# A change to a kernel

A Trainium2 kernel in raw Bass for eight cores. Each change is traced through the code before it is run; then its result is given, and at the end why.

## The inputs

From the reference program:

~~~python
kernel_name = 'mk_cond_resid_d2_seqx_r2_cf0125'
_drawn_inputs = setup_inputs
def setup_inputs(seed: int=0):
    np.random.seed(seed)
    _w = jnp.asarray
    def _rec_inputs():
        import jax
        import jax.numpy as jnp
        _rk = jax.random.key(seed)
        x = -7.109e-05 + 0.9999 * jax.random.normal(jax.random.fold_in(_rk, 1), (128, 128, 1024), jnp.float32)
        _lenS = 128 - jax.random.randint(jax.random.fold_in(_rk, 7), (128,), 0, max(1, 128 // 4) + 1, jnp.int32)
        _lenS2 = 128 - jax.random.randint(jax.random.fold_in(_rk, 8), (128,), 0, max(1, 128 // 4) + 1, jnp.int32)
        itok_B_0_7 = jax.random.randint(jax.random.fold_in(_rk, 11), (128,), 0, 8, jnp.int32)
        itok_B_0_6 = jax.random.randint(jax.random.fold_in(_rk, 12), (128,), 0, 7, jnp.int32)
        return (x, itok_B_0_7, itok_B_0_6)
    x, itok_B_0_7, itok_B_0_6 = _rec_inputs()
    def _L0_cond_setup():
        import jax, jax.numpy as jnp
        import numpy as np
        B, C, D, T, N_SUBJECTS = (128, 128, 128, 1024, 8)
        key = jax.random.key(seed)
        kx, ks, kw = jax.random.split(key, 3)
        x = jax.random.normal(kx, (B, C, T), dtype=jnp.float32)
        subjects = jax.random.randint(ks, (B,), 0, N_SUBJECTS, dtype=jnp.int64)
        weights = jax.random.normal(kw, (N_SUBJECTS, C, D), dtype=jnp.float32) * (1.0 / C ** 0.5)
        return {'x': x, 'subjects': subjects, 'weights': weights}
    _L0_cond_all = _L0_cond_setup()
    _L0_cond_in = {k: v for k, v in _L0_cond_all.items() if k in ('weights',)}
    del _L0_cond_all
    def _L1_cond_setup():
        import jax, jax.numpy as jnp
        import numpy as np
        B, T, D_IN, D_OUT = (16, 1024, 1024, 1024)
        N_ADAPTERS, RANK = (8, 16)
        key = jax.random.key(seed)
        k_x, k_w, k_a, k_b, k_s, k_idx = jax.random.split(key, 6)
        x = jax.random.normal(k_x, (B, T, D_IN), dtype=jnp.float32)
        W = jax.random.normal(k_w, (D_OUT, D_IN), dtype=jnp.float32) * (1.0 / np.sqrt(D_IN))
        A = jax.random.normal(k_a, (N_ADAPTERS, RANK, D_IN), dtype=jnp.float32) * 0.02
        Bm = jax.random.normal(k_b, (N_ADAPTERS, D_OUT, RANK), dtype=jnp.float32) * 0.02
        scalings = jnp.ones((N_ADAPTERS,), dtype=jnp.float32)
        adapter_idx = jax.random.randint(k_idx, (B,), 0, N_ADAPTERS, dtype=jnp.int32)
        return {'x': x, 'W': W, 'A': A, 'Bm': Bm, 'scalings': scalings, 'adapter_idx': adapter_idx}
    _L1_cond_all = _L1_cond_setup()
    _L1_cond_in = {k: v for k, v in _L1_cond_all.items() if k in ('W', 'A', 'Bm', 'scalings')}
    del _L1_cond_all
    return {'x': x, 'itok_B_0_7': itok_B_0_7, 'itok_B_0_6': itok_B_0_6, 'L0_cond_weights': _L0_cond_in['weights'], 'L1_cond_W': _L1_cond_in['W'], 'L1_cond_A': _L1_cond_in['A'], 'L1_cond_Bm': _L1_cond_in['Bm'], 'L1_cond_scalings': _L1_cond_in['scalings']}
def setup_inputs(seed=0):
    import zlib
    import numpy as np
    out = dict(_drawn_inputs(seed))
    spreads = {'L1_cond_scalings': (1.0, 0.2)}
    factors = {}
    for name, (base, spread) in spreads.items():
        noise = np.random.default_rng([zlib.crc32(name.encode()), seed]).standard_normal(out[name].shape)
        drawn = base * np.exp(spread * noise) if base else spread * noise
        out[name] = jnp.asarray(drawn.astype(out[name].dtype))
    for name, factor in factors.items():
        out[name] = (out[name] * factor).astype(out[name].dtype)
    return out
~~~

## The kernel

This version passes the check below. Parts that the changes do not touch are left out, as marked.

~~~python
from contextlib import ExitStack
import concourse.bass as bass
from concourse import mybir
ALU = mybir.AluOpType
ACT = mybir.ActivationFunctionType
F32 = mybir.dt.float32
F32R = mybir.dt.float32r
I32 = mybir.dt.int32
CORES = 8
P = 128
BANK = 512
LEFT_RING = 5
U_RING = 3
Z_RING = 2
WARM_UP = 13
# ... lines 16 to 34 stand in the diff
FIRST_BLOCKS = ["C11", "C21", "C12", "C22"]
U_BLOCKS = ["C11", "C22", "C21", "C12"]
SAMPLE_OF = {"C11": 0, "C12": 0, "C21": 1, "C22": 1}
HALF_OF = {"C11": 1, "C12": 0, "C21": 1, "C22": 0}
def cond_resid_kernel(nc, x, tokens, w0, wt, a_rows, b_rows, out):
    PAIRS, _, _, KH, C = x.shape
    HALF = BANK
# ... lines 42 to 44 left out
    RANK = a_rows.shape[1] // KT
    QUAD = 2 * RANK
    O = 2 * HALF
    PIECE = HALF // 2
    COPIES = P // QUAD
    SPARE = QUAD + PIECE
    AHEAD = LEFT_RING - 1
    HK = KH // 2
# ... lines 53 to 55 left out
    def turn(g):
        return g - D + 1
    def lefts(p, g):
        return g + 1 if p in FIRST_LEFTS else turn(g)
    def plain_done(g, p, name):
        return PLAIN * g + [q[:2] for q in DIRECT[g]].index((p, name)) + 1
# ... lines 62 to 65 left out
    with ExitStack() as ctx:
        def sb(name, shape, dt=F32, scope=ctx):
            return scope.enter_context(nc.sbuf_tensor(name, shape, dt))
        def sem(name):
            return ctx.enter_context(nc.semaphore(name))
        def sems(name, keys):
            return {k: sem(f"{name}_{k}") for k in keys}
        m_quad = sb("m_quad", [P, RANKED, KH, QUAD + HALF], F32R)
        m_hi = sb("m_hi", [P, len(PRODUCTS) - RANKED, KH, HALF], F32R)
        m_lo = sb("m_lo", [P, len(PRODUCTS), KH, HALF], F32R)
# ... lines 76 to 85 left out
        r_hi = sb("r_hi", [P, COPIES, QUAD], F32R)
        r_lo = sb("r_lo", [P, COPIES, QUAD], F32R)
        r_sum = sb("r_sum", [P, 2, QUAD])
# ... lines 89 to 92 left out
        with ExitStack() as prep:
            m_raw = sb("m_raw", [P, len(BLOCKS_M), KH, HALF], F32, prep)
        z_out = sb("z_out", [P, Z_RING, HALF])
        u_rest = sb("u_rest", [P, U_RING - 1, 2, HALF], F32R)
# ... lines 97 to 102 stand in the diff
        g_landed, a_landed = sem("g_landed"), sem("a_landed")
        b_landed = [sem(f"b_landed{s}") for s in range(2)]
        z_stored = [sem(f"z_stored{i}") for i in range(Z_RING)]
        z_first_stored = [sem(f"z_first_stored{i}") for i in range(Z_RING)]
        ident_ready = sem("ident_ready")
        rows_ready = sem("rows_ready")
        m_biased = sems("m_biased", ["B12", "B21"])
# ... lines 110 to 112 left out
        a_started = sem("a_started")
        first_done = sem("first_done")
# ... lines 115 to 120 left out
        c_summed = sems("c_summed", ["C12", "C21", "C22"])
        u_hi_ready = sems("u_hi_ready", U_BLOCKS)
        u_lo_ready = sems("u_lo_ready", U_BLOCKS)
        z_done = sems("z_done", U_BLOCKS)
        z_copied = sems("z_copied", U_BLOCKS)
        g_biased, g_hi_ready, g_lo_ready = sem("g_biased"), sem("g_hi_ready"), sem("g_lo_ready")
        a_differed = sem("a_differed")
        quad_hi_ready = [sem(f"quad_hi_ready{i}") for i in range(2)]
        quad_lo_ready = [sem(f"quad_lo_ready{i}") for i in range(2)]
        first_quad_hi_ready, first_quad_lo_ready = sem("first_quad_hi_ready"), sem("first_quad_lo_ready")
# ... lines 131 to 136 stand in the diff
        stack_hi_ready = [sem(f"stack_hi_ready{s}") for s in range(2)]
        stack_lo_ready = [sem(f"stack_lo_ready{s}") for s in range(2)]
        def acc_data(n):
            return acc[n][:, :, QUAD:QUAD + PIECE]
        def by_piece(ap):
            return ap.rearrange("p (b c) -> p b c", b=2)
# ... lines 143 to 149 stand in the diff
            i = PRODUCTS.index("P4" if p == "B12" else p)
            hi = m_quad[:, i, :, QUAD:QUAD + HALF] if i < RANKED else m_hi[:, i - RANKED, :, :]
            return hi, m_lo[:, i, :, :]
        def quad_columns(first, last, start):
            flat = a_raw[:, :, :].rearrange("p s (k r) -> p (s k) r", r=RANK)
            n = (last - first) * KH
# ... lines 156 to 165 stand in the diff
            return {"S1": s_sum[:, 0, :], "S2": s_sum[:, 1, :], "S3": x_block("A21"), "S4": s_sum[:, 1, :]}.get(
                LEFT[p], x_block(LEFT[p]) if LEFT[p] in BLOCKS_X else None)
        def m_block(name, h):
            return m_raw[:, BLOCKS_M.index(name), h * HK:(h + 1) * HK, :]
# ... lines 170 to 176 stand in the diff
        TABLE_SUM = {"P5": "T1", "P6": "T2", "P7": "T3", "P4": "T4"}
        TABLE_OF = {"B11": "P1", "B21": "P2", "B12": "B12", "B22": "P3"}
        def wait_over(eng, name):
# ... lines 180 to 182 left out
            eng.wait_ge(t_ready["T4" if name == "B22" else "T2"], 2)
        def u_index(name, g):
            return u_seq.index((g, name))
        def u_part(name, g, part):
            m = u_index(name, g)
# ... lines 188 to 193 stand in the diff
        def z_place(m):
            if m < len(FIRST_BLOCKS):
# ... lines 196 to 205 left out
        def wait_left_free(eng, n):
            if n >= LEFT_RING:
# ... lines 208 to 210 left out
                else:
                    eng.wait_ge(first_done, plain_done(g, p, {"P1": "B12", "P7": "B12", "P2": "B22", "P4": "B22"}[p]))
        def wait_table_source(eng, p, h):
            if p in TABLE_SUM:
                eng.wait_ge(t_ready[TABLE_SUM[p]], h + 1)
            elif TABLE_SOURCE[p] in m_biased:
                eng.wait_ge(m_biased[TABLE_SOURCE[p]], pieces(p)[h][1])
            else:
                eng.wait_ge(m_landed[TABLE_SOURCE[p]][h], 16)
        def wait_u_free(eng, name, g):
            i = u_index(name, g)
            if i >= U_RING:
                before_g, before = u_seq[i - U_RING]
                eng.wait_ge(z_done[before], before_g + 1)
            if U_RING < i < 2 * U_RING:
                wait_over(eng, ("B11", "B12")[i - U_RING - 1])
        block = ctx.enter_context(nc.Block())
        @block.sync
        def _(sp):
            def load_x(name, g):
                if g:
                    p = {"A11": "P1", "A12": "P2", "A21": "P7", "A22": "P4"}[name]
                    sp.wait_ge(left_hi_ready[p], g)
                    sp.wait_ge(left_lo_ready[p], g)
                    if g > D:
                        sp.wait_ge(sum_ready[{"A11": "S3", "A12": "S4", "A21": "S3", "A22": "S1"}[name]], turn(g - 1))
                sp.dma_start(x_block(name), x[g, BLOCKS_X.index(name)].rearrange("p k c -> p (k c)")).then_inc(x_landed[name], 16)
            def load_m(name, h):
                i, j = int(name[1]) - 1, int(name[2]) - 1
                a, b = PIECES[name][h]
                sp.dma_start(m_piece(name, h), wt[i, j, a // HK, :, a % HK * HALF:(a % HK + b - a) * HALF].rearrange("p (k c) -> p k c", k=b - a))\
                  .then_inc(m_landed[name][h], 16)
            def store_z(name, g):
                m = u_index(name, g)
                sp.wait_ge(z_copied[name], g + 1)
                sp.dma_start(out[2 * g + SAMPLE_OF[name], :, HALF_OF[name] * HALF:(HALF_OF[name] + 1) * HALF],
                             z_place(m)).then_inc((z_first_stored if m < len(FIRST_BLOCKS) else z_stored)[m % Z_RING], 16)
            load_x("A11", 0)
# ... lines 249 to 274 stand in the diff
                load_x(name, 3)
            store_z("C22", 1)
            store_z("C11", 2)
# ... lines 278 to 290 left out
        def _(pool):
# ... lines 292 to 294 left out
            def gather_a(g):
                if g:
# ... lines 297 to 307 stand in the diff
                if g:
                    pool.wait_ge(g_hi_ready, g)
# ... lines 310 to 326 left out
            def bias_m(name, h):
                pool.wait_ge(m_landed[name][h], 16)
                for k in range(*PIECES[name][h]):
                    tile = m_raw[:, BLOCKS_M.index(name), k, k * P:(k + 1) * P]
                    nc.gpsimd.tensor_tensor(tile, tile, ident[:, :], ALU.add).then_inc(m_biased[name], 1)
            def make_sum(name, g):
# ... lines 333 to 352 left out
                nc.gpsimd.tensor_tensor(to, ins[0], ins[1], op).then_inc(sum_ready[name], 1)
# ... lines 354 to 357 left out
            pool.wait_ge(rows_ready, 3)
            pool.wait_ge(ident_ready, 2)
# ... lines 360 to 369 stand in the diff
            gather_g(1)
            bias_g(1)
# ... lines 372 to 395 left out
        def _(act):
            def split_left(n):
                if n < len(seq):
                    g, p = seq[n]
                    wait_left_source(act, n)
                    wait_left_free(act, n)
                    nc.scalar.copy(left_hi[:, n % LEFT_RING, :, :].rearrange("p k c -> p (k c)"), left_source(p))\
                      .then_inc(left_hi_ready[p], 1)
            def split_table(p, parts=None):
# ... lines 405 to 411 stand in the diff
                    at = slice(*pieces(p)[i])
                    nc.scalar.copy(table(p)[0][:, at, :], m_raw[:, BLOCKS_M.index(TABLE_SOURCE[p]), at, :]).then_inc(table_hi[p], 1)
            def save_p1(g):
                act.wait_ge(product_done["P1"], turn(g))
                if g > D:
                    act.wait_ge(u_lo_ready["C21"], g)
                else:
                    wait_over(act, "B12")
                nc.scalar.copy(by_piece(chain[:, 0, :]), acc_data("c")).then_inc(p1_saved, 1)
            def split_u(name, g):
                if g < D:
# ... lines 423 to 428 stand in the diff
                    source = acc_data("c")
                else:
                    act.wait_ge(c_summed[name], turn(g))
                    source = by_piece(chain[:, {"C21": 0, "C12": 1, "C22": 2}[name], :])
                wait_u_free(act, name, g)
                nc.scalar.copy(by_piece(u_part(name, g, 0)), source).then_inc(u_hi_ready[name], 1)
            def split_piece(c):
                wait_u_free(act, "C12", PAIRS - 1)
                act.wait_ge(c_summed["C12"], turn(PAIRS - 1) + c)
                nc.scalar.copy(by_piece(u_part("C12", PAIRS - 1, 0))[:, c, :], by_piece(chain[:, 1, :])[:, c, :])\
# ... lines 439 to 456 stand in the diff
                act.wait_ge(g_biased, g + 1)
                if g >= 2:
                    act.wait_ge(z_done["C12" if g - 2 >= D else "C22"], g - 1)
                nc.scalar.copy(g_now[:, g % 2, :, 0, :], g_raw[:, :, :]).then_inc(g_hi_ready, 1)
            def split_b(s, g):
                act.wait_ge(b_landed[s], 16 * (g + 1))
                if g:
                    act.wait_ge(z_done[before_last(s, g - 1)], g)
                nc.scalar.activation(b_now[:, s, :], b_raw[:, s, 0:O], ACT.Copy, scale=b_raw[:, s, O:O + 1]).then_inc(b_hi_ready[s], 1)
            def split_r(s, g):
                if s == 0:
                    if g >= D:
# ... lines 469 to 475 stand in the diff
                if g + s:
                    act.wait_ge(r_mixed[1 - s], g + s)
                nc.scalar.copy(r_hi[:, :, :], source.unsqueeze(1).to_broadcast([P, COPIES, QUAD])).then_inc(r_hi_ready[s], 1)
            def fill_stack(s, g):
                act.wait_ge(r_mixed[s], g + 1)
                if g:
                    act.wait_ge(z_done[before_last(s, g - 1)], g)
                nc.scalar.copy(stack[:, s, :], r_mix_bank(s, g)).then_inc(stack_hi_ready[s], 1)
            def copy_z(name, g):
# ... lines 485 to 490 left out
                elif m >= len(FIRST_BLOCKS):
                    act.wait_ge(z_stored[m % Z_RING], 16 * ((m - len(FIRST_BLOCKS)) // Z_RING))
# ... lines 493 to 495 left out
            act.dma_start(ids[:, :], tokens).then_inc(ids_landed, 16)
            def first_pair():
# ... lines 498 to 559 stand in the diff
                save_p1(g)
                if g > D:
# ... lines 562 to 567 stand in the diff
                copy_z("C22", g - 1)
                if g > D:
                    copy_z("C21", g - 1)
# ... lines 571 to 606 left out
        def _(dve):
            def split_left(n):
                if n < len(seq):
                    g, p = seq[n]
                    wait_left_source(dve, n)
                    wait_left_free(dve, n)
                    dve.wait_ge(left_hi_ready[p], lefts(p, g))
                    nc.vector.tensor_tensor(left_lo[:, n % LEFT_RING, :, :].rearrange("p k c -> p (k c)"), left_source(p),
                                            left_hi[:, n % LEFT_RING, :, :].rearrange("p k c -> p (k c)"), ALU.subtract)\
                      .then_inc(left_lo_ready[p], 1)
# ... lines 617 to 632 left out
            def split_table(p, h):
                wait_table_source(dve, p, h)
                dve.wait_ge(table_hi[p], h + 1)
                at = slice(*pieces(p)[h])
                hi, lo = [t[:, at, :] for t in table(p)]
                nc.vector.tensor_tensor(lo, m_raw[:, BLOCKS_M.index(TABLE_SOURCE[p]), at, :], hi, ALU.subtract).then_inc(table_lo[p], 1)
# ... lines 639 to 655 left out
            def split_u(name, g):
# ... lines 657 to 660 left out
                if g < D or name == "C11":
                    source = acc_data(DIRECT_ACCUMULATOR[g][name] if g < D else "c")
                else:
                    source = by_piece(chain[:, {"C21": 0, "C12": 1, "C22": 2}[name], :])
# ... lines 665 to 675 stand in the diff
                dve.wait_ge(g_hi_ready, g + 1)
                nc.vector.tensor_tensor(g_now[:, g % 2, :, 1, :], g_raw[:, :, :], g_now[:, g % 2, :, 0, :], ALU.subtract)\
                  .then_inc(g_lo_ready, 1)
            def split_b(s, g):
                dve.wait_ge(b_hi_ready[s], g + 1)
                low = b_now[P // 2:P, s, :]
                nc.vector.scalar_tensor_tensor(low, b_raw[P // 2:P, s, 0:O], b_raw[P // 2:P, s, O:O + 1], low, ALU.mult, ALU.subtract)\
# ... lines 683 to 697 stand in the diff
                dve.wait_ge(r_lo_ready[1], g)
# ... lines 699 to 705 stand in the diff
                dve.wait_ge(stack_hi_ready[s], g + 1)
                for q in range(1, COPIES, 2):
                    part = stack[q * QUAD:(q + 1) * QUAD, s, :]
                    nc.vector.tensor_tensor(part, r_mix_bank(s, g)[q * QUAD:(q + 1) * QUAD, :], part, ALU.subtract)\
                      .then_inc(stack_lo_ready[s], 1)
# ... lines 711 to 728 left out
            def first_pair():
                split_left(0)
# ... lines 731 to 793 stand in the diff
                split_table("P4", 0)
                split_quads(1, 2)
                split_table("P4", 1)
# ... lines 797 to 847 left out
        def _(pe):
# ... lines 849 to 860 left out
            def multiply(to, n, i, p, ranked_from, starts, made=False, before=None):
                hi, lo = table(p)
                for k in range(KH):
# ... lines 864 to 868 left out
                    for part, side in ((left_hi, hi), (left_hi, lo), (left_lo, hi)):
                        for b in range(2):
                            if k >= ranked_from and b == 0 and side is hi:
                                at = slice(0 if part is left_hi else RANK, QUAD + PIECE)
# ... lines 873 to 875 left out
                            done = mm(cols, part[:, n % LEFT_RING, k, :], rhs,
                                      start=starts and k == 0 and part is left_hi and side is hi,
                                      stop=k == KH - 1 and part is left_lo, skip_group_check=True)
                return done
# ... lines 880 to 936 stand in the diff
                    pe.wait_ge(r_lo_ready[0], g)
                if p == "P2":
                    pe.wait_ge(p1_saved, turn(g))
                if p == "P6":
                    pe.wait_ge(stack_lo_ready[1], COPIES // 2 * g)
                    pe.wait_ge(r_summed, g)
# ... lines 943 to 955 left out
                if p == "P3":
                    pe.wait_ge(c_summed["C22"], turn(g))
                    pe.wait_ge(r_part_saved, turn(g))
# ... lines 959 to 963 left out
            def mix_r(s, g):
# ... lines 965 to 983 stand in the diff
                    before_g, before = u_seq[i - 2]
                    pe.wait_ge(z_copied[before], before_g + 1)
                for c in range(pieces):
                    cols = slice(c * HALF // pieces, (c + 1) * HALF // pieces)
                    pe.wait_ge(u_hi_ready[name], g + 1 + c)
                    pe.wait_ge(u_lo_ready[name], g + 1 + c)
# ... lines 990 to 992 left out
            def add_rank(name, g):
                s, bank, h = SAMPLE_OF[name], z_bank(u_index(name, g)), HALF_OF[name]
                pe.wait_ge(stack_lo_ready[s], COPIES // 2 * (g + 1))
                pe.wait_ge(b_lo_ready[s], g + 1)
                mm(bank, stack[:, s, :], b_now[:, s, h * HALF:(h + 1) * HALF], start=False, stop=True,
                   skip_group_check=True).then_inc(z_done[name], 1)
            def open_clock():
                pe.wait_ge(ident_ready, 2)
                for _ in range(WARM_UP):
# ... lines 1002 to 1043 stand in the diff
                if g > D:
                    mix_u("C21", g - 1)
# ... lines 1046 to 1069 left out
def kernel(x, itok_B_0_7, itok_B_0_6, L0_cond_weights, L1_cond_W, L1_cond_A, L1_cond_Bm, L1_cond_scalings):
# ... lines 1071 to 1076 left out
    NB, C, T = x.shape
    NA, RANK, _ = A.shape
# ... lines 1079 to 1102 left out
~~~

## The check

Each version is built for the chip and then run in the instruction-level simulator with its race detector on. The run must end, and the outputs must be finite and agree with the reference within bounds. A version can fail by a data race, a semaphore race, a deadlock, NaN or inf, wrong values, a read of memory that it has not written, or a refusal by the build. The simulator fills memory that was never written with NaN and refuses most reads of bytes that still belong to an earlier tile. The race detector takes semaphore waits and drains, with what follows from them, as order. Queue order serves between TensorE's matmuls and transposes, except in the row-tile case below; on another engine it does not order a compute instruction's write after an earlier compute instruction's read, whatever the distance. It also counts as data races, when nothing orders them, two engines on one PSUM bank and 32-partition quadrant, reads included; two matmuls from different row tiles of one tiling mode into one bank and quadrant; and two Pool instructions in which different Q7 cores both read or both write the same 16 partitions, the cores being counted from each operand's start partition. A wait on an engine's compute instruction covers its earlier compute instructions. Most reads of SBUF or PSUM bytes last written under another tensor's name are refused, padding included.

## Change 1, to the kernel above

~~~diff
--- before.py
+++ after.py
@@ -16,19 +16,19 @@
 PITCH = 256
 BLOCKS_X = ["A11", "A12", "A21", "A22"]
 BLOCKS_M = ["B11", "B12", "B22", "B21"]
-PIECES = {"B11": [(0, 1), (1, 2), (2, 3), (3, 4)], "B21": [(0, 1), (1, 2), (2, 3), (3, 4)], "B12": [(0, 2), (2, 4)], "B22": [(0, 2), (2, 4)]}
+PIECES = {"B11": [(0, 1), (1, 2), (2, 3), (3, 4)], "B12": [(0, 1), (1, 2), (2, 3), (3, 4)], "B21": [(0, 2), (2, 4)], "B22": [(0, 2), (2, 4)]}
 PRODUCTS = ["P1", "P2", "P5", "P4", "P6", "P7", "P3"]
 RANKED = 4
 LEFT = {"P1": "A11", "P2": "A12", "P3": "S4", "P4": "A22", "P5": "S1", "P6": "S2", "P7": "S3"}
 ACCUMULATOR = {"P6": "a", "P7": "a", "P4": "a", "P5": "b", "P3": "b", "P1": "c", "P2": "c"}
 ORDER = ["P1", "P2", "P6", "P5", "P7", "P4", "P3"]
-DIRECT = [[("P1", "B11", "b"), ("P7", "B11", "c"), ("P2", "B21", "b"), ("P4", "B21", "c"),
-           ("P1", "B12", "a"), ("P2", "B22", "a"), ("P7", "B12", "b"), ("P4", "B22", "b")],
-          [("P1", "B11", "c"), ("P2", "B21", "c"), ("P7", "B11", "a"), ("P4", "B21", "a"),
+DIRECT = [[("P1", "B11", "b"), ("P7", "B11", "c"), ("P1", "B12", "a"), ("P7", "B12", "z"),
+           ("P2", "B21", "b"), ("P2", "B22", "a"), ("P4", "B21", "c"), ("P4", "B22", "z")],
+          [("P1", "B11", "b"), ("P2", "B21", "b"), ("P7", "B11", "a"), ("P4", "B21", "a"),
            ("P1", "B12", "c"), ("P2", "B22", "c"), ("P7", "B12", "b"), ("P4", "B22", "b")]]
 DIRECT_LEFTS = [["P1", "P7", "P2", "P4"], ["P1", "P2", "P7", "P4"]]
 FIRST_LEFTS = ["P1", "P2", "P7", "P4"]
-DIRECT_ACCUMULATOR = [{"C11": "b", "C21": "c", "C12": "a", "C22": "b"}, {"C11": "c", "C21": "a", "C12": "c", "C22": "b"}]
+DIRECT_ACCUMULATOR = [{"C11": "b", "C21": "c", "C12": "a", "C22": "z"}, {"C11": "b", "C21": "a", "C12": "c", "C22": "b"}]
 DIRECT_LAST = {"C11": ("P2", "B21"), "C21": ("P4", "B21"), "C12": ("P2", "B22"), "C22": ("P4", "B22")}
 D = len(DIRECT)
 PLAIN = len(DIRECT[0])
@@ -97,6 +97,7 @@
         chain = sb("chain", [P, 3, HALF])
         acc = {n: ctx.enter_context(nc.psum_tensor(f"acc_{n}", [P, 2, BANK], F32)) for n in "abc"}
         z_ps = ctx.enter_context(nc.psum_tensor("z_ps", [P, 2, BANK], F32))
+        acc["z"] = z_ps
         ids_landed = sem("ids_landed")
         m_landed = {b: [sem(f"{b}_landed{h}") for h in range(len(PIECES[b]))] for b in BLOCKS_M}
         x_landed = sems("x_landed", BLOCKS_X)
@@ -131,6 +132,7 @@
         b_hi_ready = [sem(f"b_hi_ready{s}") for s in range(2)]
         b_lo_ready = [sem(f"b_lo_ready{s}") for s in range(2)]
         r_part_saved, r_summed = sem("r_part_saved"), sem("r_summed")
+        first_r_part_saved = sem("first_r_part_saved")
         r_hi_ready = [sem(f"r_hi_ready{s}") for s in range(2)]
         r_lo_ready = [sem(f"r_lo_ready{s}") for s in range(2)]
         r_mixed = [sem(f"r_mixed{s}") for s in range(2)]
@@ -143,7 +145,9 @@
         def acc_rank(n):
             return acc[n][:, 0, 0:QUAD]
         def r_mix_bank(s, g):
-            return acc["ca"[s]][:, 0, SPARE:SPARE + P] if g else z_ps[:, s, 0:P]
+            if g < D:
+                return acc[DIRECT_ACCUMULATOR[g][("C11", "C21")[s]]][:, 0, SPARE:SPARE + P]
+            return acc["ca"[s]][:, 0, SPARE:SPARE + P]
         def before_last(s, g):
             return "C12" if s == 0 else "C21" if g >= D else "C22"
         def table(p):
@@ -156,10 +160,14 @@
             return m_quad[:, first:last, :, 0:QUAD].rearrange("p o k r -> p (o k) r"), flat[:, start * KH:start * KH + n, :]
         def quads(group, g):
             if g == 0:
-                return quad_columns(0, 4, 0)
+                return quad_columns(0, 2, 0) if group == 0 else quad_columns(3, 4, 2)
             return quad_columns(0, 3, 0) if group == 0 else quad_columns(3, 4, 3)
         def first_quads(i):
             return quad_columns(i, i + 1, 2 + i)
+        def quads_made(group, g):
+            return g + 1 if group == 0 else 1 if g == 0 else turn(g) + 1
+        def first_quads_made(i, g):
+            return g * (i + 1) + 1
         def x_block(name):
             return x_in[:, BLOCKS_X.index(name), :]
         def left_source(p):
@@ -170,7 +178,7 @@
         def m_piece(name, i):
             return m_raw[:, BLOCKS_M.index(name), slice(*PIECES[name][i]), :]
         def pieces(p):
-            return PIECES[{"P1": "B11", "P2": "B21"}.get(p, "B12")]
+            return PIECES[{"P1": "B11", "B12": "B12"}.get(p, "B22")]
         def parts_up_to(p, k):
             return [a <= k for a, _ in pieces(p)].count(True)
         TABLE_SOURCE = {"P1": "B11", "P2": "B21", "B12": "B12", "P3": "B22", "P5": "B11", "P7": "B12", "P6": "B22", "P4": "B21"}
@@ -188,6 +196,8 @@
             i = m % U_RING
             if 0 < m < U_RING:
                 return m_hi[:, PRODUCTS.index("P6") - RANKED, 2 * (m - 1) + part, :]
+            if m == U_RING:
+                return m_lo[:, PRODUCTS.index("P6"), part, :]
             return u_first[:, part, :] if i == 0 else u_rest[:, i - 1, part, :]
         def z_bank(m):
             return z_ps[:, m % 2, :] if m < len(u_seq) - 1 else acc["c"][:, 1, :]
@@ -249,26 +259,22 @@
             for h in range(4):
                 load_m("B11", h)
             load_x("A21", 0)
+            load_m("B12", 0)
+            load_m("B12", 1)
+            sp.wait_ge(a_started, 2)
+            load_m("B12", 2)
+            load_m("B12", 3)
             load_x("A12", 0)
             load_m("B21", 0)
             load_m("B21", 1)
-            sp.wait_ge(a_started, 2)
-            load_m("B21", 2)
-            load_m("B21", 3)
+            load_m("B22", 0)
+            load_m("B22", 1)
             load_x("A22", 0)
-            for name in ("B12", "B22"):
-                for h in range(2):
-                    load_m(name, h)
-            for name in ("A11", "A12", "A21", "A22"):
-                load_x(name, 1)
-            store_z("C11", 0)
-            store_z("C21", 0)
-            load_x("A11", 2)
-            load_x("A12", 2)
-            store_z("C12", 0)
-            load_x("A21", 2)
-            store_z("C22", 0)
-            load_x("A22", 2)
+            for g in (1, 2):
+                for name in ("A11", "A12", "A21", "A22"):
+                    load_x(name, g)
+            for name in FIRST_BLOCKS:
+                store_z(name, 0)
             for name in FIRST_BLOCKS[:3]:
                 store_z(name, 1)
             for name in ("A11", "A21", "A12", "A22"):
@@ -297,11 +303,13 @@
                     pool.wait_ge(quad_hi_ready[0], g)
                     pool.wait_ge(quad_lo_ready[0], g)
                     if g > D:
-                        pool.wait_ge(quad_hi_ready[1], turn(g - 1))
-                        pool.wait_ge(quad_lo_ready[1], turn(g - 1))
-                    elif g == D:
-                        pool.wait_ge(first_quad_hi_ready, 2)
-                        pool.wait_ge(first_quad_lo_ready, 2)
+                        pool.wait_ge(quad_hi_ready[1], turn(g - 1) + 1)
+                        pool.wait_ge(quad_lo_ready[1], turn(g - 1) + 1)
+                    else:
+                        pool.wait_ge(quad_hi_ready[1], 1)
+                        pool.wait_ge(quad_lo_ready[1], 1)
+                        pool.wait_ge(first_quad_hi_ready, 1 if g == 1 else 3)
+                        pool.wait_ge(first_quad_lo_ready, 1 if g == 1 else 3)
                 for s in range(2):
                     gather(a_raw[:, s, :], a_rows, 1, 2 * g + s, a_landed, a_started)
             def gather_g(g):
@@ -360,10 +368,10 @@
             gather_a(0)
             gather_g(0)
             for i in range(4):
-                bias_m("B21", i)
+                bias_m("B12", i)
+            bias_m("B21", 0)
+            bias_m("B21", 1)
             bias_g(0)
-            bias_m("B12", 0)
-            bias_m("B12", 1)
             gather_b(0, 0)
             gather_b(1, 0)
             gather_a(1)
@@ -405,7 +413,7 @@
                 if p == "P4":
                     act.wait_ge(first_done, plain_done(D - 1, "P7", "B12"))
                 if p == "P6":
-                    for m in range(1, U_RING):
+                    for m in range(1, U_RING + 1):
                         act.wait_ge(z_done[FIRST_BLOCKS[m]], 1)
                 for i in parts or range(len(pieces(p))):
                     wait_table_source(act, p, i)
@@ -423,6 +431,8 @@
                     act.wait_ge(first_done, block_done(g, name))
                     if name == "C21":
                         act.wait_ge(r_summed, g + 1)
+                    if (g, name) == (0, "C22"):
+                        act.wait_ge(first_r_part_saved, 1)
                     source = acc_data(DIRECT_ACCUMULATOR[g][name])
                 elif name == "C11":
                     act.wait_ge(product_done["P2"], turn(g))
@@ -439,18 +449,18 @@
                   .then_inc(u_hi_ready["C12"], 1)
             def split_quads(group, g):
                 if 1 <= g <= D and group == 0:
-                    act.wait_ge(first_done, PLAIN * (g - 1) + len(FIRST_LEFTS))
+                    act.wait_ge(first_done, max(plain_done(g - 1, *DIRECT_LAST[c]) for c in ("C11", "C21")))
                 elif g > D:
                     for p in (("P1", "P2", "P5"), ("P4",))[group]:
                         act.wait_ge(product_done[p], turn(g - 1))
-                if group == 0:
+                if group == 0 or g == 0:
                     act.wait_ge(a_landed, 32 * (g + 1))
                 else:
                     act.wait_ge(a_differed, turn(g))
                 cols, raw = quads(group, g)
                 nc.scalar.copy(cols[:, :, RANK:QUAD], raw).then_inc(quad_hi_ready[group], 1)
-            def split_first_quads(i):
-                act.wait_ge(first_done, plain_done(1, ("P1", "P2")[i], ("B11", "B21")[i]))
+            def split_first_quads(i, g):
+                act.wait_ge(first_done, plain_done(g, ("P1", "P2")[i], ("B11", "B21")[i]))
                 cols, raw = first_quads(i)
                 nc.scalar.copy(cols[:, :, RANK:QUAD], raw).then_inc(first_quad_hi_ready, 1)
             def split_g(g):
@@ -469,7 +479,7 @@
                         act.wait_ge(product_done["P2"], turn(g))
                     else:
                         act.wait_ge(first_done, block_done(g, "C11"))
-                    source = acc_rank("c" if g else "b")
+                    source = acc_rank(DIRECT_ACCUMULATOR[g]["C11"] if g < D else "c")
                 else:
                     act.wait_ge(r_summed, g + 1)
                     source = r_sum[:, 1, :]
@@ -498,62 +508,63 @@
                 split_left(0)
                 split_table("P1")
                 split_left(1)
+                split_table("B12", (0, 1))
+                split_quads(0, 0)
+                split_quads(1, 0)
+                split_table("B12", (2, 3))
                 split_left(2)
-                split_quads(0, 0)
                 split_table("P2")
+                split_table("P5", (0,))
+                split_table("P3")
                 split_left(3)
-                split_table("B12", (0,))
                 split_g(0)
                 split_u("C11", 0)
                 split_r(0, 0)
-                split_table("B12", (1,))
-                split_table("P3")
+                split_first_quads(1, 0)
+                split_table("P5", (1,))
+                split_u("C12", 0)
+                fill_stack(0, 0)
+                split_left(4)
+                split_b(0, 0)
+                split_quads(0, 1)
                 split_r(1, 0)
-                fill_stack(0, 0)
                 split_u("C21", 0)
-                split_b(0, 0)
+                split_left(5)
+                split_u("C22", 0)
                 fill_stack(1, 0)
-                split_left(4)
-                split_quads(0, 1)
-                split_left(5)
-                split_table("P5")
-                split_u("C12", 0)
                 split_b(1, 0)
                 split_g(1)
-                copy_z("C11", 0)
                 split_left(6)
                 split_table("P7", (0,))
-                copy_z("C21", 0)
-                split_u("C22", 0)
+                split_first_quads(0, 1)
+                split_left(7)
                 split_table("P7", (1,))
-                split_left(7)
             def second_pair():
-                split_first_quads(0)
-                copy_z("C12", 0)
-                split_table("P6", (0,))
-                split_first_quads(1)
+                split_first_quads(1, 1)
                 split_u("C11", 1)
                 split_r(0, 1)
+                copy_z("C11", 0)
+                copy_z("C21", 0)
+                fill_stack(0, 1)
+                copy_z("C12", 0)
+                split_r(1, 1)
+                split_u("C21", 1)
+                split_b(0, 1)
+                split_quads(0, 2)
+                split_left(8)
                 copy_z("C22", 0)
-                split_table("P6", (1,))
-                split_b(0, 1)
-                split_left(8)
-                fill_stack(0, 1)
-                split_u("C21", 1)
-                split_r(1, 1)
-                split_quads(0, 2)
+                split_g(2)
+                split_left(9)
+                fill_stack(1, 1)
                 split_b(1, 1)
-                split_left(9)
+                split_table("P6")
+                split_u("C12", 1)
                 copy_z("C11", 1)
-                fill_stack(1, 1)
-                split_g(2)
-                split_u("C12", 1)
                 split_left(10)
                 copy_z("C21", 1)
                 split_left(11)
                 split_table("P4")
                 split_quads(1, 2)
-                copy_z("C12", 1)
                 split_u("C22", 1)
             def pair_start(g):
                 n = base(g) + AHEAD
@@ -562,6 +573,8 @@
                     fill_stack(1, g - 1)
                     split_u("C12", g - 1)
                 split_left(n)
+                if g == D:
+                    copy_z("C12", g - 1)
                 split_left(n + 1)
                 split_u("C11", g)
                 split_r(0, g)
@@ -665,11 +678,11 @@
                 nc.vector.tensor_tensor(by_piece(u_part(name, g, 1)), source, by_piece(u_part(name, g, 0)), ALU.subtract)\
                   .then_inc(u_lo_ready[name], 1)
             def split_quads(group, g):
-                dve.wait_ge(quad_hi_ready[group], turn(g) if group else g + 1)
+                dve.wait_ge(quad_hi_ready[group], quads_made(group, g))
                 cols, raw = quads(group, g)
                 nc.vector.tensor_tensor(cols[:, :, 0:RANK], raw, cols[:, :, RANK:QUAD], ALU.subtract).then_inc(quad_lo_ready[group], 1)
-            def split_first_quads(i):
-                dve.wait_ge(first_quad_hi_ready, i + 1)
+            def split_first_quads(i, g):
+                dve.wait_ge(first_quad_hi_ready, first_quads_made(i, g))
                 cols, raw = first_quads(i)
                 nc.vector.tensor_tensor(cols[:, :, 0:RANK], raw, cols[:, :, RANK:QUAD], ALU.subtract).then_inc(first_quad_lo_ready, 1)
             def split_g(g):
@@ -683,15 +696,20 @@
                   .then_inc(b_lo_ready[s], 1)
             def save_r_part(g):
                 dve.wait_ge(product_done["P5"], turn(g))
-                if g > D:
-                    dve.wait_ge(r_summed, g)
+                dve.wait_ge(r_summed, g if g > D else 1)
                 nc.vector.tensor_copy(r_sum[:, 0, :], acc_rank("b")).then_inc(r_part_saved, 1)
+            def save_first_r_part():
+                dve.wait_ge(first_done, plain_done(0, "P7", "B12"))
+                nc.vector.tensor_copy(r_sum[:, 0, :], acc_rank("z")).then_inc(first_r_part_saved, 1)
             def sum_r(g):
                 if g < D:
                     dve.wait_ge(first_done, block_done(g, "C21"))
                     if g:
                         dve.wait_ge(r_lo_ready[1], g)
-                    nc.vector.tensor_copy(r_sum[:, 1, :], acc_rank(DIRECT_ACCUMULATOR[g]["C21"])).then_inc(r_summed, 1)
+                        nc.vector.tensor_copy(r_sum[:, 1, :], acc_rank(DIRECT_ACCUMULATOR[g]["C21"])).then_inc(r_summed, 1)
+                    else:
+                        dve.wait_ge(first_r_part_saved, 1)
+                        nc.vector.tensor_tensor(r_sum[:, 1, :], acc_rank("c"), r_sum[:, 0, :], ALU.add).then_inc(r_summed, 1)
                     return
                 dve.wait_ge(product_done["P4"], turn(g))
                 dve.wait_ge(r_part_saved, turn(g))
@@ -699,7 +717,7 @@
                 nc.vector.tensor_tensor(r_sum[:, 1, :], acc_rank("a"), r_sum[:, 0, :], ALU.add).then_inc(r_summed, 1)
             def split_r(s, g):
                 dve.wait_ge(r_hi_ready[s], g + 1)
-                source = acc_rank("c" if g else "b") if s == 0 else r_sum[:, 1, :]
+                source = acc_rank(DIRECT_ACCUMULATOR[g]["C11"] if g < D else "c") if s == 0 else r_sum[:, 1, :]
                 nc.vector.tensor_tensor(r_lo[:, :, :], source.unsqueeze(1).to_broadcast([P, COPIES, QUAD]), r_hi[:, :, :],
                                         ALU.subtract).then_inc(r_lo_ready[s], 1)
             def fill_stack(s, g):
@@ -731,63 +749,68 @@
                 for i in range(4):
                     split_table("P1", i)
                 split_left(1)
+                split_table("B12", 0)
+                split_table("B12", 1)
+                split_quads(0, 0)
+                split_quads(1, 0)
+                split_table("B12", 2)
+                split_table("B12", 3)
                 split_left(2)
-                split_quads(0, 0)
-                for i in range(4):
-                    split_table("P2", i)
+                make_t("T1", 0)
+                split_table("P2", 0)
+                split_table("P2", 1)
+                split_table("P5", 0)
+                split_table("P3", 0)
+                split_table("P3", 1)
                 split_left(3)
-                split_table("B12", 0)
+                save_first_r_part()
                 split_g(0)
                 split_u("C11", 0)
                 split_r(0, 0)
-                split_table("B12", 1)
-                make_t("T1", 0)
-                split_table("P3", 0)
+                split_first_quads(1, 0)
+                make_t("T1", 1)
+                split_table("P5", 1)
+                split_u("C12", 0)
+                fill_stack(0, 0)
+                split_left(4)
+                split_b(0, 0)
                 sum_r(0)
-                split_table("P3", 1)
+                split_quads(0, 1)
                 split_r(1, 0)
-                fill_stack(0, 0)
                 split_u("C21", 0)
-                make_t("T1", 1)
+                split_left(5)
+                make_t("T3", 0)
+                split_u("C22", 0)
                 fill_stack(1, 0)
-                split_b(0, 0)
-                split_left(4)
-                split_quads(0, 1)
-                split_u("C12", 0)
-                make_t("T3", 0)
+                make_t("T2", 0)
                 split_b(1, 0)
-                split_left(5)
-                split_table("P5", 0)
-                split_table("P5", 1)
+                split_g(1)
                 split_left(6)
-                make_t("T2", 0)
-                split_u("C22", 0)
                 make_t("T3", 1)
                 make_t("T2", 1)
-                split_g(1)
+                split_first_quads(0, 1)
+                split_left(7)
                 split_table("P7", 0)
-                split_left(7)
             def second_pair():
-                split_first_quads(0)
-                split_table("P7", 1)
-                split_first_quads(1)
-                split_table("P6", 0)
+                split_first_quads(1, 1)
                 split_u("C11", 1)
                 split_r(0, 1)
-                split_b(0, 1)
-                split_table("P6", 1)
+                split_table("P7", 1)
                 fill_stack(0, 1)
-                split_left(8)
                 make_t("T4", 0)
                 sum_r(1)
+                split_r(1, 1)
                 split_u("C21", 1)
-                split_r(1, 1)
+                split_b(0, 1)
                 split_quads(0, 2)
-                split_b(1, 1)
-                make_t("T4", 1)
+                split_left(8)
+                split_g(2)
                 split_left(9)
                 fill_stack(1, 1)
-                split_g(2)
+                split_b(1, 1)
+                split_table("P6", 0)
+                make_t("T4", 1)
+                split_table("P6", 1)
                 split_u("C12", 1)
                 split_left(10)
                 split_left(11)
@@ -880,57 +903,55 @@
             def rank_only(to, left, slot):
                 for k in range(KH):
                     for part, at in ((left_hi, slice(0, QUAD)), (left_lo, slice(RANK, QUAD))):
-                        done = mm(to[:, 0, at], part[:, left, k, :], m_quad[:, slot, k, at], start=False,
-                                  stop=k == KH - 1, skip_group_check=True)
-                return done
+                        mm(to[:, 0, at], part[:, left, k, :], m_quad[:, slot, k, at], start=False,
+                           stop=k == KH - 1, skip_group_check=True)
             def plain_product(g, q):
                 p, name, n = DIRECT[g][q]
                 left, right = (len(FIRST_LEFTS) * g + DIRECT_LEFTS[g].index(p)) % LEFT_RING, TABLE_OF[name]
-                slot = {"P1": 0, "P7": 0, "P2": 1, "P4": 1}[p]
                 pe.wait_ge(left_hi_ready[p], g + 1)
                 pe.wait_ge(left_lo_ready[p], g + 1)
-                if g == 0 and q in (0, 1, 3):
-                    ranked_from = KH
-                elif q < len(FIRST_LEFTS):
+                slot = {"B11": 0, "B21": 1, "B12": 3, "B22": None}[name]
+                ranked_from = KH
+                if (g, p, name) == (0, "P7", "B12"):
+                    ranked_from = 0
+                    pe.wait_ge(quad_hi_ready[1], quads_made(1, 0))
+                    pe.wait_ge(quad_lo_ready[1], quads_made(1, 0))
+                elif name in ("B11", "B21") and (g or name == "B21"):
                     ranked_from = 0
                     if p in ("P7", "P4"):
-                        pe.wait_ge(first_quad_hi_ready, slot + 1)
-                        pe.wait_ge(first_quad_lo_ready, slot + 1)
+                        pe.wait_ge(first_quad_hi_ready, first_quads_made(slot, g))
+                        pe.wait_ge(first_quad_lo_ready, first_quads_made(slot, g))
                     else:
-                        pe.wait_ge(quad_hi_ready[0], g + 1)
-                        pe.wait_ge(quad_lo_ready[0], g + 1)
-                else:
-                    ranked_from = KH
+                        pe.wait_ge(quad_hi_ready[0], quads_made(0, g))
+                        pe.wait_ge(quad_lo_ready[0], quads_made(0, g))
                 starts = name in ("B11", "B12")
-                if starts and g == 0 and q == 6:
-                    pe.wait_ge(u_lo_ready["C11"], 1)
-                    pe.wait_ge(r_lo_ready[0], 1)
+                if (g, q) == (0, 7):
+                    pe.wait_ge(first_r_part_saved, 1)
                 if starts and g == 1:
                     if q == 0:
-                        pe.wait_ge(u_lo_ready["C21"], 1)
-                        pe.wait_ge(r_summed, 1)
+                        pe.wait_ge(u_lo_ready["C11"], 1)
+                        pe.wait_ge(stack_lo_ready[0], COPIES // 2)
                     if q == 2:
                         pe.wait_ge(u_lo_ready["C12"], 1)
                     if q == 4:
+                        pe.wait_ge(u_lo_ready["C21"], 1)
+                        pe.wait_ge(stack_lo_ready[1], COPIES // 2)
+                    if q == 6:
                         pe.wait_ge(u_lo_ready["C11"], 2)
                         pe.wait_ge(stack_lo_ready[0], COPIES // 2 * 2)
-                    if q == 6:
-                        pe.wait_ge(u_lo_ready["C22"], 1)
                 def rank_of_first():
+                    pe.wait_ge(quad_hi_ready[0], 1)
+                    pe.wait_ge(quad_lo_ready[0], 1)
                     rank_only(acc["b"], DIRECT_LEFTS[0].index("P1"), 0)
-                    rank_only(acc["c"], DIRECT_LEFTS[0].index("P7"), 2)
-                done = multiply(acc[n], left, slot, right, ranked_from, starts, made=g == 0,
-                                before=(HK, rank_of_first) if (g, q) == (0, 2) else None)
-                if (g, q) == (0, 3):
-                    done = rank_only(acc["c"], left, 3)
-                done.then_inc(first_done, 1)
+                multiply(acc[n], left, slot, right, ranked_from, starts, made=g == 0,
+                         before=(HK, rank_of_first) if (g, q) == (0, 3) else None).then_inc(first_done, 1)
             def product(p, g):
                 i, n = PRODUCTS.index(p), seq.index((g, p))
                 pe.wait_ge(left_hi_ready[p], lefts(p, g))
                 pe.wait_ge(left_lo_ready[p], lefts(p, g))
                 if i < RANKED:
-                    pe.wait_ge(quad_hi_ready[i // 3], turn(g) if i // 3 else g + 1)
-                    pe.wait_ge(quad_lo_ready[i // 3], turn(g) if i // 3 else g + 1)
+                    pe.wait_ge(quad_hi_ready[i // 3], quads_made(i // 3, g))
+                    pe.wait_ge(quad_lo_ready[i // 3], quads_made(i // 3, g))
                 if p == "P1":
                     pe.wait_ge(stack_lo_ready[0], COPIES // 2 * g)
                     pe.wait_ge(u_lo_ready["C11" if g > D else "C12"], g)
@@ -965,19 +986,19 @@
                 pe.wait_ge(r_hi_ready[s], g + 1)
                 pe.wait_ge(r_lo_ready[s], g + 1)
                 pe.wait_ge(g_lo_ready, g + 1)
+                pe.wait_ge(*((u_lo_ready["C11"], g + 1) if s == 0 else (c_summed["C21"], turn(g)) if g >= D
+                             else (u_lo_ready["C21"], g + 1)))
                 if g:
-                    pe.wait_ge(*((u_lo_ready["C11"], g + 1) if s == 0 else (c_summed["C21"], turn(g)) if g >= D
-                                 else (u_lo_ready["C21"], g + 1)))
                     pe.wait_ge(stack_lo_ready[s], COPIES // 2 * g)
                 for part, half in ((r_hi, 0), (r_hi, 1), (r_lo, 0)):
                     done = mm(r_mix_bank(s, g), part[:, :, :].rearrange("p q r -> p (q r)"), g_now[:, g % 2, s, half, :],
-                              start=(g, half) == (0, 0) and part is r_hi, stop=part is r_lo, skip_group_check=True)
+                              start=False, stop=part is r_lo, skip_group_check=True)
                 done.then_inc(r_mixed[s], 1)
             def mix_u(name, g, pieces=1):
                 s, i = SAMPLE_OF[name], u_index(name, g)
                 pe.wait_ge(g_lo_ready, g + 1)
                 if i < 2:
-                    pe.wait_ge(stack_lo_ready[i], COPIES // 2)
+                    pe.wait_ge(u_lo_ready["C22"], 1)
                 elif i == len(u_seq) - 1:
                     pe.wait_ge(u_lo_ready["C11"], PAIRS)
                 else:
@@ -1002,42 +1023,41 @@
                     mm(z_ps[:, 0, 0:P], ident[:, :], ident[:, :], start=True, stop=True)
             def plain_pairs():
                 open_clock()
-                for q in range(4):
+                for q in range(6):
                     plain_product(0, q)
                 mix_r(0, 0)
-                plain_product(0, 4)
+                plain_product(0, 6)
+                plain_product(0, 7)
                 mix_r(1, 0)
+                plain_product(1, 0)
                 mix_u("C11", 0)
-                plain_product(0, 5)
+                plain_product(1, 1)
+                add_rank("C11", 0)
                 mix_u("C21", 0)
-                plain_product(0, 6)
-                add_rank("C11", 0)
-                plain_product(0, 7)
+                plain_product(1, 2)
                 add_rank("C21", 0)
+                mix_r(0, 1)
                 mix_u("C12", 0)
-                plain_product(1, 0)
+                plain_product(1, 3)
                 add_rank("C12", 0)
                 mix_u("C22", 0)
-                plain_product(1, 1)
+                plain_product(1, 4)
                 add_rank("C22", 0)
-                plain_product(1, 2)
-                mix_r(0, 1)
-                plain_product(1, 3)
+                mix_r(1, 1)
                 mix_u("C11", 1)
-                plain_product(1, 4)
-                mix_r(1, 1)
+                plain_product(1, 5)
                 add_rank("C11", 1)
-                plain_product(1, 5)
                 mix_u("C21", 1)
                 plain_product(1, 6)
                 add_rank("C21", 1)
-                mix_u("C12", 1)
                 plain_product(1, 7)
-                add_rank("C12", 1)
             def pair(g):
                 product("P1", g)
                 if g > D:
                     mix_r(1, g - 1)
+                else:
+                    mix_u("C12", g - 1)
+                    add_rank("C12", g - 1)
                 mix_u("C22", g - 1)
                 product("P2", g)
                 add_rank("C22", g - 1)
~~~

### Trace

1. Hunks in diff order.
- Constants: B12 gets four pieces and B21 two. DIRECT[0] is reordered and puts C22 of pair 0 in accumulator "z". DIRECT[1] moves C11 to "b".
- `acc["z"] = z_ps`: both banks of z_ps serve as an accumulator.
- New semaphore `first_r_part_saved`.
- `r_mix_bank`: the R mix of pairs 0 and 1 goes to the spare columns of acc b/c and b/a.
- `quads`, `quads_made`, `first_quads_made`: slots and counts of the rank columns.
- `pieces`: P1 follows B11, B12 follows B12, the rest B22.
- `u_part`: m == 3 moves into `m_lo` of P6.
- SP loads and stores reordered.
- Pool: `gather_a` waits, bias order.
- ACT: P6 table waits, `split_u` of C22, quad waits, `split_r` source, new order, `copy_z("C12", 1)` moved.
- DVE: `save_first_r_part`, `sum_r(0)` as an add, new order.
- PE: `rank_of_first`, new waits, `mix_r` with `start=False`, `mix_u` waiting on C22, new order.

2. Pair 0 rank sums. C11 needs P1 and P2 against sample 0's halves: P2·B21 uses slot 1, and P1 comes from `rank_only(acc["b"], ..., 0)`. `quad_columns(0, 2, 0)` fills slots 0 and 1 with them. C21 needs A21 and A22 against sample 1: P7·B12 in "z" uses slot 3 (`quad_columns(3, 4, 2)`), and P4·B21 in "c" uses slot 1 after `split_first_quads(1, 0)` with start 3. `sum_r(0)` adds `acc_rank("c")` and the saved z part. The values are right.

3. Counts. `first_quads_made` gives (1,0)→1, (0,1)→2, (1,1)→3, the order in which ACT issues them. `quads_made(1, 0)` is 1 and `quads_made(1, 2)` is 2. `gather_a(1)` waits for 1 first quad, `gather_a(2)` for 3. Closed.

4. Does left slot 0 go too early? `rank_of_first` runs inside q = 3 and reads slot 0, while the free rule for P1 is `plain_done(0, "P1", "B12")` = 3, met at q = 2. The rule alone is too weak. However, `split_left(5)` on ACT follows `split_u("C12", 0)` and `split_u("C21", 0)`, whose `first_done` waits are for P2·B22 (6) and P4·B21 (7) by DIRECT_LAST. DVE writes after `left_hi_ready`. Those waits cover q = 3. Closed.

5. PSUM marks for `mix_r` with `start=False`. P1·B11 with `starts` clears the marks of acc b bank 0, and P7·B11 those of acc c bank 0. By the Trainium skill's PSUM page, the first matmul clears a whole 2 KiB bank over the quadrants it writes, and a later unflagged one overwrites where the bit is clear. Columns 288 to 415 are not written in between, given QUAD 32 and PIECE 256. `mix_r` waits for u_lo and r_lo, so the bank's readers are done. Closed.

6. z_ps as accumulator. C22 of pair 0 fills both banks, and the U mixes of C11 and C21 write the same banks. `mix_u` now has `if i < 2: pe.wait_ge(u_lo_ready["C22"], 1)`, so C22's split must be read out first. As bank protection this is right. The question is what that split itself waits for.

7. `split_u("C22", 0)` on ACT takes the `g < D` branch (first_done, then `first_r_part_saved`), then reaches `wait_u_free(act, name, g)`, which applies to every branch. That function is unchanged: `if i >= U_RING: before_g, before = u_seq[i - U_RING]; eng.wait_ge(z_done[before], before_g + 1)`. U_RING is still 3.
The definition of u_seq is left out. The printed lines fix the index: the P6 table waits on `z_done[FIRST_BLOCKS[m]]` for m in 1..3 to free the places that `u_part` gives m = 1..3, so pair 0 follows FIRST_BLOCKS, C11 is 0 and C22 is 3. Thus ACT waits for `z_done["C11"]` ≥ 1.

8. Who raises `z_done["C11"]` first? `add_rank("C11", 0)`. PE issues `plain_product(1, 0)`, `mix_u("C11", 0)`, `plain_product(1, 1)`, `add_rank("C11", 0)`. `mix_u("C11", 0)` has i = 0 and waits for `u_lo_ready["C22"]` ≥ 1.
That increment is DVE's subtract in `split_u("C22", 0)`, whose operand `u_part(name, g, 0)` is the high part that ACT has not written. DVE's own waits are partly left out, but the difference needs `u_hi_ready["C22"]`.
The ring is: PE at `mix_u("C11", 0)` → DVE C22 low → ACT C22 high → `z_done["C11"]` → PE.

9. Could the new place for m = 3 have lifted the wait? `u_part` returns `m_lo` of P6 for m == 3, so u_first is no longer shared with C11 there, and the wait guards nothing. It is still executed: hunk offsets go from +8 at old line 188, with two lines added, to +10 at old line 249, and `wait_u_free` lies between them untouched. In the old order `mix_u` of i < 2 waited only on `stack_lo_ready[i]`, so C22's split could follow C11's z.

10. Remaining places. SP loads of pair 2 wait on lefts up to n = 7; lefts 6 and 7 come after `split_u("C22", 0)` on ACT, so they stop too, as a consequence. `copy_z("C12", 1)` in `pair_start(2)` waits on a `mix_u` after P1 of pair 2, whose lefts are split earlier; that closes.

11. Ranking: the ring of steps 7 and 8 is met on every schedule, since each wait needs an increment issued behind another of them on an in-order queue. No earlier fault appeared in steps 2 to 5. The forecast is that ACT, DVE and PE stand still around C22 of pair 0 and the run does not end.

Verdict before the run: it deadlocks (chance of passing: 3 in 100).

### Result

The version deadlocked.

~~~text
DeadlockException: Deadlock detected!
simulate(): machine quiescent with 9 timeline(s) still parked — deadlock:
  Core 0: PE waits for DVE, DVE waits for PE.
  Core 0: PE is stuck at I-2345 (EventSemaphore, just before kernel.py:1012): u_lo_ready_C22 (Sem187) is 0 and must be >= 1. DVE I-1374 (TensorTensor, kernel.py:678) would add 1, but comes 1 instruction after I-1373, where DVE is stuck; 7 more instructions would add to it.
  Core 0: DVE is stuck at I-1373 (EventSemaphore, just before kernel.py:678): z_done_C11 (Sem190) is 0 and must be >= 1. PE I-2379 (Matmult, kernel.py:1018) would add 1, but comes 31 instructions after I-2345, where PE is stuck; 7 more instructions would add to it.
  Core 0: ACT is stuck at I-696 (TensorCopy, kernel.py:444): z_done_C11 (Sem190) is 0 and must be >= 1. PE I-2379 (Matmult, kernel.py:1018) would add 1, but comes 31 instructions after I-2345, where PE is stuck; 7 more instructions would add to it.
  Core 0: SP is stuck at I-88 (EventSemaphore, just before kernel.py:247): left_hi_ready_P7 (Sem160) is 1 and must be >= 2. ACT I-705 (TensorCopy, kernel.py:410) would add 1, but comes 5 instructions after I-696, where ACT is stuck; 6 more instructions would add to it.
  Core 0: PL is stuck at I-312 (EventSemaphore, just before kernel.py:299): b_hi_ready1 (Sem209) is 0 and must b
~~~

## Trying a fix

Steps 7 to 9 found this fault. The message's `z_done_C11` of 0 holds ACT at I-696 and DVE at I-1373, while PE at I-2345 needs `u_lo_ready_C22`. Index 3 now has its own place, so its ring wait guards nothing. SP's wait and the cut Pool line likely follow.

~~~diff
--- before.py
+++ after.py
@@ -230,5 +230,5 @@
         def wait_u_free(eng, name, g):
             i = u_index(name, g)
-            if i >= U_RING:
+            if i > U_RING:
                 before_g, before = u_seq[i - U_RING]
                 eng.wait_ge(z_done[before], before_g + 1)
~~~

C22 of pair 0 writes the still unused `m_lo` place of P6, so ACT and DVE can finish it before PE mixes C11. Index 6 returns to `u_first` after `z_done["C22"]`, which in PE order covers the reads of C11. The P6 table already waits for indices 1 to 3. No space or count changes. The printed order of both pairs closes; the left-out waits of `make_t` and `copy_z` could still hide a second fault. Chance of passing: 66 in 100.

The patched version passed the check.

The pass confirms that without the ring wait for index 3 the run ends with correct values and no race reported; the patched version was not run on a chip. The patch cures the fault and adds no order. Only index 3 changes, so nothing that the change set out to do is given up, and the printed code shows no second place to mend. The waits of `make_t` and `copy_z` that the forecast left open hid no fault that the check finds.

## Why change 1 failed

The rule is that each engine holds its queue at an unmet wait, so a wait must not depend on an increment that stands behind its own result. It comes from the in-order queues. Before the change these lines were safe because `mix_u` for the first two blocks waited on `stack_lo_ready[i]`, which did not need the split of C22. These are ordinary semaphore waits, so a chip would hang too (not run).

The trace in hindsight. The forecast of the deadlock was right, and steps 7 and 8 decided it. Step 7 took the index from printed lines although the definition of `u_seq` is left out, and step 8 left DVE's own wait open. The message settles both: DVE too waits for `z_done_C11`. Step 9's claim that the wait "guards nothing" is borne out by the patched version, which drops it for index 3. Step 4 rests partly on the left-out middle of `wait_left_free`, of which only the opening test and the last branch are printed. Step 9's "waited only on `stack_lo_ready[i]`" holds for the old `i < 2` branch alone: `mix_u` also waits for `g_lo_ready` and for its own block's `u_hi_ready` and `u_lo_ready`, none of which needs C22's split.

To carry over. When a block is moved out of a ring buffer to a place of its own and an accumulator is shared with the consumer's bank, recheck the ring's free-slot wait for that index against the new wait on the consumer's engine.
